# A change to a kernel

A Trainium2 kernel in Tile for eight cores. Each change is traced through the code before it is run; then its result is given, and at the end why.

## The inputs

From the reference program:

~~~python
kernel_name = 'mk_sandwich_d1_jaxref_r8_35064e'
~~~

The reference program's inputs, by name, type and shape, before any split over the cores:

~~~text
L0_attn_x: bfloat16 [8, 512, 128]
L0_attn_Wq: bfloat16 [128, 128]
L0_attn_bq: bfloat16 [128]
L0_attn_Wk: bfloat16 [128, 8]
L0_attn_bk: bfloat16 [8]
L0_attn_Wv: bfloat16 [128, 8]
L0_attn_bv: bfloat16 [8]
L0_attn_Wo: bfloat16 [128, 128]
L0_attn_bo: bfloat16 [128]
L0_ffn_Wqkv: bfloat16 [6, 128, 3072]
L0_ffn_q_scale: bfloat16 [6, 64]
L0_ffn_k_scale: bfloat16 [6, 64]
L0_ffn_Wo: bfloat16 [6, 1024, 128]
L0_ffn_ln_g: bfloat16 [6, 128]
L0_ffn_ln_b: bfloat16 [6, 128]
L0_ffn_W1: bfloat16 [6, 128, 682]
L0_ffn_b1: bfloat16 [6, 682]
L0_ffn_W2: bfloat16 [6, 341, 128]
L0_ffn_b2: bfloat16 [6, 128]
~~~

## The kernel

This version passes the check below.

~~~python
import contextlib
import ml_dtypes
import numpy as np
import concourse.bass as bass
import concourse.tile as tile
from concourse import mybir
BF = mybir.dt.bfloat16
F32 = mybir.dt.float32
ACT = mybir.ActivationFunctionType
ALU = mybir.AluOpType
AX = mybir.AxisListType
NOSYNC = mybir.DependencyInfo(mybir.DependencyClass.NoSync, mybir.DependencyReason.DATA)
S = 512
D = 128
NB = 4
DEPTH = 6
HID = 341
ORDER = (
    "M00 k0 S00 k1 S01 k2 k3 PP0 S10 k4 V00 k5 S11 k6 PP1 V01 k7 A0 A1 A2 A3 q0 V10 T0 q1 V11 W0 B0 b0 T1 W1 B1 b1 prep L0 vm0 L1 w vm1 w G B2 b2 B3 ve0 ve1 w w H b3 F vm2 vm3 w R0 R2 R1 R3 Z ve2 ve3 kp"
).split()
XNAMES = "M00 S00 S01 PP0 S10 V00 S11 PP1 V01 V10 T0 V11 W0 T1 W1 L0 L1 G H F Z".split()
LN2_15 = float(15.0 * np.log(2.0))
def input_shard_spec():
    return {"L0_attn_x": (("core_a", "core_b", "hbm"), None, None)}
def _tables():
    half = np.arange(0, 64, 2, dtype=np.float64)
    inv = 1.0 / 10000.0 ** (half / 64)
    t = np.arange(S, dtype=np.float64)
    ang = inv[:, None] * t[None, :]
    base = (half + 0.4 * 64) / (1.4 * 64)
    scale = base[:, None] ** ((t[None, :] - S // 2) / 16.0)
    c, s = np.cos(ang), np.sin(ang)
    rep = lambda a: np.concatenate([a] * 4, 0)
    sg = lambda a: np.concatenate([-a, a, -a, a], 0)
    return np.stack([rep(c * scale), sg(s * scale), rep(c / scale), sg(s / scale)], 1).astype(ml_dtypes.bfloat16)
def _consts():
    k = np.arange(128)[:, None]
    q = np.arange(128)[None, :]
    ident = np.eye(128)
    band = np.where((q >= k) & (q <= k + 32), 0.0, -1e30)
    caus = np.where(q >= k, 0.0, -1e30)
    prev = np.full((128, 128), -1e30)
    r = np.arange(32)
    prev[96:128, 0:32] = np.where(r[None, :] <= r[:, None], 0.0, -1e30)
    cm = np.eye(128) - 1.0 / 128
    on = np.full((128, 128), 1.0 / 128)
    sel = np.zeros((128, 16, 32))
    for c in range(16):
        sel[0:64, c, c] = 1
        sel[64:128, c, 16 + c] = 1
    rm = np.zeros((128, 4))
    for p in range(128):
        rm[p, (p // 8) % 4] = 1
    b = np.concatenate([ident, band, caus, prev, cm, on, sel.reshape(128, 512)], 1)
    return b.astype(ml_dtypes.bfloat16), np.concatenate([np.eye(128), rm], 1).astype(np.float32)
class K:
    def __init__(self, tc, ins, outs):
        self.tc, self.nc, self.ins, self.outs = tc, tc.nc, ins, outs
    def load(self):
        nc, tc, I = self.nc, self.tc, self.ins
        cp = self.cp
        cb_np, cf_np = _consts()
        self.x_tok = cp.tile([128, NB, D], BF, name="x_tok")
        nc.sync.dma_start(self.x_tok[:], I["L0_attn_x"][0].rearrange("(b p) d -> p b d", p=128))
        cb = cp.tile([128, 6 * 128 + 512], BF, name="cb")
        nc.sync.dma_start(cb[:], nc.inline_tensor(cb_np, name="cbd")[:])
        cf = cp.tile([128, 132], F32, name="cf")
        nc.gpsimd.dma_start(cf[:], nc.inline_tensor(cf_np, name="cfd")[:])
        self.cb = cb
        v = lambda i: cb[:, 128 * i : 128 * (i + 1)]
        self.ident, self.band, self.caus, self.prevm, self.cm, self.on128 = [v(i) for i in range(6)]
        self.sel = cb[:, 768:1280].rearrange("p (c r) -> p c r", r=32)
        self.identf = cf[:, 0:128]
        self.rm = cf[:, 128:132]
        self.wq0 = cp.tile([128, 128], BF, name="wq0")
        nc.sync.dma_start(self.wq0[:], I["L0_attn_Wq"][:])
        self.wk0 = cp.tile([128, 16, 8], BF, name="wk0")
        self.wkv = cp.tile([128, 16], BF, name="wkv")
        nc.sync.dma_start(self.wkv[:, 0:8], I["L0_attn_Wk"][:])
        nc.sync.dma_start(self.wkv[:, 8:16], I["L0_attn_Wv"][:])
        self.wo0 = cp.tile([128, 128], BF, name="wo0")
        nc.sync.dma_start(self.wo0[:], I["L0_attn_Wo"][:])
        rows = cp.tile([1, 128 + 128 + 8 + 8], BF, name="rows0")
        nc.gpsimd.dma_start(rows[:, 0:128], I["L0_attn_bq"][:][None, :])
        nc.gpsimd.dma_start(rows[:, 128:256], I["L0_attn_bo"][:][None, :])
        nc.gpsimd.dma_start(rows[:, 256:264], I["L0_attn_bk"][:][None, :])
        nc.gpsimd.dma_start(rows[:, 264:272], I["L0_attn_bv"][:][None, :])
        self.bq0, self.bo0, self.bk0, self.bv0 = rows[:, 0:128], rows[:, 128:256], rows[:, 256:264], rows[:, 264:272]
        self.ones_row = cp.tile([1, 512], BF, name="ones_row")
        nc.vector.memset(self.ones_row[:], 1.0)
        self.onesf = cp.tile([128, 1], F32, name="onesf")
        nc.vector.memset(self.onesf[:], 1.0)
        self.eps = cp.tile([128, 2], F32, name="eps")
        nc.vector.memset(self.eps[:, 0:1], 1e-5)
        nc.vector.memset(self.eps[:, 1:2], LN2_15)
        self.vaug = []
        for i in range(6):
            t = cp.tile([128, 16, 65], BF, name=f"vaug{i}")
            nc.gpsimd.memset(t[:, :, 64:65], 1.0)
            self.vaug.append(t)
        self.v0 = cp.tile([128, NB, 9], BF, name="v0")
        nc.gpsimd.memset(self.v0[:, :, 8:9], 1.0)
        self.tab0 = cp.tile([128, 4, S], BF, name="tab0")
        nc.gpsimd.dma_start(self.tab0[:], nc.inline_tensor(_tables(), name="tabd")[:])
        qs = cp.tile([128, 4, DEPTH], BF, name="qs")
        for j, nm in ((0, "L0_ffn_q_scale"), (2, "L0_ffn_k_scale")):
            a = I[nm].rearrange("l d -> d l")
            for hh in (0, 64):
                nc.gpsimd.dma_start(qs[hh : hh + 64, j, :], a[:])
                nc.gpsimd.dma_start(qs[hh : hh + 32, j + 1, :], a[32:64])
                nc.gpsimd.dma_start(qs[hh + 32 : hh + 64, j + 1, :], a[0:32])
        self.qs_bf = qs
        self.qs = cp.tile([128, 4, DEPTH], F32, name="qsf")
        gb = cp.tile([128, 3, DEPTH], BF, name="gb")
        for j, nm in enumerate(("L0_ffn_ln_g", "L0_ffn_ln_b", "L0_ffn_b2")):
            nc.gpsimd.dma_start(gb[:, j, :], I[nm].rearrange("l d -> d l"))
        self.gb = gb
        self.gbf = cp.tile([128, 3, DEPTH], F32, name="gbf")
        self.wqkv, self.wo, self.w1, self.w2, self.b1 = {}, {}, {}, {}, {}
        for l in range(DEPTH):
            self.load_layer(l)
        self.wk_rep = cp.tile([128, 16, 8], BF, name="wk_rep")
        nc.vector.tensor_copy(self.wk_rep[:], self.wkv[:, None, 0:8].to_broadcast([128, 16, 8]))
        self.bk_rep = cp.tile([1, 16, 8], BF, name="bk_rep")
        nc.vector.tensor_copy(self.bk_rep[:], self.bk0[:, None, :].to_broadcast([1, 16, 8]))
    def load_wqkv(self, l):
        if l < DEPTH:
            w = self.wqp.tile([128, 3072], BF, name="wqkv")
            self.nc.sync.dma_start(w[:], self.ins["L0_ffn_Wqkv"][l])
            self.wqkv[l] = w
    def load_layer(self, l):
        if l >= DEPTH:
            return
        nc, I, wl = self.nc, self.ins, self.wl
        if l < 3:
            self.load_wqkv(l)
        wo = wl.tile([128, 8, 128], BF, name="wo")
        nc.sync.dma_start(wo[:], I["L0_ffn_Wo"][l].rearrange("(c p) d -> p c d", p=128))
        w1 = wl.tile([128, 2, 384], BF, name="w1")
        nc.gpsimd.memset(w1[:, :, HID:384], 0.0)
        nc.sync.dma_start(w1[:, :, 0:HID], I["L0_ffn_W1"][l].rearrange("p (g h) -> p g h", g=2))
        w2 = wl.tile([128, 3, 128], BF, name="w2")
        nc.gpsimd.memset(w2[64:128, 2, :], 0.0)
        nc.sync.dma_start(w2[:, 0:2, :], I["L0_ffn_W2"][l, 0:256].rearrange("(c p) d -> p c d", p=128))
        nc.sync.dma_start(w2[0 : HID - 256, 2, :], I["L0_ffn_W2"][l, 256:HID])
        b1 = wl.tile([1, 2, 384], BF, name="b1")
        nc.gpsimd.memset(b1[:], 0.0)
        nc.sync.dma_start(b1[:, :, 0:HID], I["L0_ffn_b1"][l].rearrange("(o g h) -> o g h", o=1, g=2))
        self.wo[l], self.w1[l], self.w2[l], self.b1[l] = wo, w1, w2, b1
    def scale_prep(self):
        self.nc.gpsimd.tensor_copy(self.qs[:], self.qs_bf[:])
        self.nc.gpsimd.tensor_copy(self.gbf[:], self.gb[:])
    def layer_tab(self, l):
        nc = self.nc
        tab = self.tp.tile([128, 4, S], BF, name="tab")
        for j in range(4):
            nc.gpsimd.tensor_scalar(tab[:, j, :], self.tab0[:, j, :], self.qs[:, j, l : l + 1], None, ALU.mult)
        return tab
    def ffn_prep(self):
        nc = self.nc
        pt = self.qp()[:].rearrange("p a t -> p (a t)")[:, 0 : DEPTH * 6].rearrange("p (l g c) -> p l g c", g=2, c=3)
        first = True
        for l in range(DEPTH):
            w1 = self.w1[l]
            for g in range(2):
                for c in range(3):
                    hs = slice(128 * c, 128 * c + 128)
                    nc.tensor.matmul(pt[:, l, g, c : c + 1], w1[:, g, hs], self.gb[:, 1, l : l + 1], start=first, stop=False, skip_group_check=True)
                    nc.tensor.matmul(pt[:, l, g, c : c + 1], self.b1[l][:, g, hs], self.ones_row[:, 0:1], start=False, stop=True, skip_group_check=True)
                    first = False
        b1g = self.cp.tile([128, DEPTH, 2, 3], F32, name="b1g")
        nc.vector.tensor_copy(b1g[:], pt)
        for l in range(DEPTH):
            w1 = self.w1[l]
            nc.vector.tensor_scalar(w1[:], w1[:], self.gbf[:, 0, l : l + 1], None, ALU.mult)
        return b1g
    def qp(self):
        return self.qpool.tile([128, 2, 256], F32, name="qp")
    def bigp(self, name="big"):
        return self.big.tile([128, 8, 128], F32, name="big")
    def sm(self, shape, dt):
        return self.small.tile(shape, dt, name="sm")
    def ln_tok(self, src, name):
        nc = self.nc
        st = self.wp.tile([128, 6], F32, name="st")
        mv = self.wp.tile([128, 2], F32, name="mv")
        rs = self.wp.tile([128, 2], F32, name="rs")
        nc.vector.bn_stats(st[:], src)
        nc.vector.bn_aggr(mv[:], st[:])
        self.exp_act(rs[:, 0:1], mv[:, 1:2], ACT.Ln, bias=self.eps[:, 0:1])
        self.exp_act(rs[:, 1:2], rs[:, 0:1], ACT.Exp, scale=-0.5)
        return mv, rs
    def attn0_pre(self):
        nc = self.nc
        big = lambda: self.bigp()
        xnT = self.ap.tile([128, S], BF, name="xnT")
        tp = self.sm([128, NB, 128], BF)
        for b in range(NB):
            mv, rs = self.ln_tok(self.x_tok[:, b, :], "a")
            xn = self.wp.tile([128, 128], BF, name="xn")
            nc.vector.tensor_scalar(xn[:], self.x_tok[:, b, :], mv[:, 0:1], rs[:, 1:2], ALU.subtract, ALU.mult)
            nc.tensor.transpose(tp[:, b, :], xn[:], self.ident)
        nc.vector.tensor_copy(xnT[:], tp[:].rearrange("p b t -> p (b t)"))
        qp = self.sm([128, S], F32)
        nc.tensor.matmul(qp[:], self.wq0[:], xnT[:], start=True, stop=False)
        nc.tensor.matmul(qp[:], self.bq0, self.ones_row[:], start=False, stop=True)
        qT = self.ap.tile([128, S], BF, name="qT")
        nc.scalar.copy(qT[:], qp[:])
        kp = self.sm([128, S], F32)
        nc.tensor.matmul(kp[:], self.wk_rep[:].rearrange("p a b -> p (a b)"), xnT[:], start=True, stop=False)
        nc.tensor.matmul(kp[:], self.bk_rep[:].rearrange("p a b -> p (a b)"), self.ones_row[:], start=False, stop=True)
        kz = self.ap.tile([128, 4, S], BF, name="kz")
        for v in range(4):
            nc.vector.tensor_scalar(kz[:, v, :], kp[:], self.rm[:, v : v + 1], None, ALU.mult)
        vp = self.sm([128, NB, 8], F32)
        for b in range(NB):
            nc.tensor.matmul(vp[:, b, :], xnT[:, b * 128 : (b + 1) * 128], self.wkv[:, 8:16], start=True, stop=False)
            nc.tensor.matmul(vp[:, b, :], self.ones_row[:, 0:128], self.bv0, start=False, stop=True)
        nc.vector.tensor_copy(self.v0[:, :, 0:8], vp[:])
        self.qT, self.kz = qT, kz
    def sub_max(self, ps, mT, h0):
        for i in range(8):
            self.nc.tensor.matmul(ps[:, i, :], self.ident[:, h0 + i : h0 + i + 1].to_broadcast([128, 128]), mT[:],
                                  start=False, stop=True, skip_group_check=True)
    def neg_max_t(self, mx):
        nc = self.nc
        nm = self.wp.tile([128, 128], BF, name="nm")
        nc.vector.memset(nm[:], 0.0)
        nc.vector.tensor_scalar(nm[:, 0:16], mx, -1.0, None, ALU.mult)
        t = self.sm([128, 128], BF)
        nc.tensor.transpose(t[:], nm[:], self.ident)
        mT = self.wp.tile([128, 128], BF, name="mT")
        nc.vector.tensor_copy(mT[:], t[:])
        return mT
    def row_max0(self, qb):
        nc = self.nc
        mx = self.wp.tile([128, 5, 16], F32, name="mx0")
        for kb in range(qb + 1):
            for h0 in (0, 8):
                ps = self.bigp()
                if kb == qb:
                    for a in range(2):
                        nc.tensor.matmul(ps[:, 4 * a : 4 * a + 4, :], self.caus, self.ident[:, None, :].to_broadcast([128, 4, 128]),
                                         start=True, stop=False, skip_group_check=True)
                for v in range(4):
                    for a in range(2):
                        g = h0 // 4 + a
                        nc.tensor.matmul(ps[:, 4 * a + v, :], self.qT[32 * g : 32 * g + 32, qb * 128 : qb * 128 + 128], self.kz[32 * g : 32 * g + 32, v, kb * 128 : kb * 128 + 128],
                                         start=(kb != qb and v == 0), stop=True, skip_group_check=True)
                nc.vector.tensor_reduce(mx[:, kb, h0 : h0 + 8], ps[:], axis=AX.X, op=ALU.max)
        nc.vector.tensor_reduce(mx[:, 4, :], mx[:, 0 : qb + 1, :].rearrange("p k h -> p h k"), axis=AX.X, op=ALU.max)
        return self.neg_max_t(mx[:, 4, :])
    def attn0_block(self, qb):
        nc = self.nc
        qT, kz, x1 = self.qT, self.kz, self.x1
        sc = 1.0 / float(np.sqrt(8.0).astype(np.float32))
        P = {}
        mT = self.row_max0(qb) if self.safe else None
        for kb in [qb] + list(range(qb)):
            if qb == 2 and kb != qb:
                P[kb] = self.pp.tile([128, 2, 2, 4, 128], BF, name="P")[:].rearrange("p u a c t -> p (u a c) t")
            else:
                P[kb] = self.p0p.tile([128, 16, 128], BF, name="P0")[:]
            for h0 in (0, 8):
                ps = self.bigp()
                if kb == qb:
                    for a in range(2):
                        nc.tensor.matmul(ps[:, 4 * a : 4 * a + 4, :], self.ident, self.caus[:, None, :].to_broadcast([128, 4, 128]),
                                         start=True, stop=False, skip_group_check=True)
                for v in range(4):
                    for a in range(2):
                        g = h0 // 4 + a
                        nc.tensor.matmul(ps[:, 4 * a + v, :], kz[32 * g : 32 * g + 32, v, kb * 128 : kb * 128 + 128], qT[32 * g : 32 * g + 32, qb * 128 : qb * 128 + 128],
                                         start=(kb != qb and v == 0), stop=True, skip_group_check=True)
                if self.safe:
                    self.sub_max(ps, mT, h0)
                self.exp_act(P[kb][:, h0 : h0 + 8, :], ps[:], ACT.Exp, scale=sc)
        if True:
            o = self.sm([128, 16, 9], F32)
            for h in range(16):
                for kb in range(qb + 1):
                    nc.tensor.matmul(o[:, h, :], P[kb][:, h, :], self.v0[:, kb, :],
                                     start=(h == 0 and kb == 0), stop=(kb == qb), skip_group_check=True)
            rd = self.den0[:, qb, :]
            nc.vector.reciprocal(rd, o[:, :, 8])
            on = self.wp.tile([128, 16, 8], BF, name="on0")
            nc.vector.tensor_tensor(on[:], o[:, :, 0:8], rd[:, :, None].to_broadcast([128, 16, 8]), ALU.mult)
            ot = self.sm([128, 128], BF)
            nc.tensor.transpose(ot[:], on[:].rearrange("p a b -> p (a b)"), self.ident)
            oT = self.wp.tile([128, 128], BF, name="oT0")
            nc.vector.tensor_copy(oT[:], ot[:])
            ap = self.sm([128, 128], F32)
            nc.tensor.matmul(ap[:], oT[:], self.wo0[:], start=True, stop=False)
            nc.tensor.matmul(ap[:], self.ones_row[:, 0:128], self.bo0, start=False, stop=True)
            mv, rs = self.ln_tok(ap[:], "b")
            ln = self.wp.tile([128, 128], F32, name="ln0")
            nc.vector.tensor_scalar(ln[:], ap[:], mv[:, 0:1], rs[:, 1:2], ALU.subtract, ALU.mult)
            nc.vector.tensor_tensor(x1[:, qb, :], ln[:], self.x_tok[:, qb, :], ALU.add)
            mv, rs = self.ln_tok(x1[:, qb, :], "c")
            xl = self.wp.tile([128, 128], F32, name="xl")
            nc.vector.tensor_scalar(xl[:], x1[:, qb, :], mv[:, 0:1], rs[:, 1:2], ALU.subtract, ALU.mult)
            zt = self.sm([128, 128], F32)
            nc.tensor.transpose(zt[:], xl[:], self.identf)
            nc.vector.tensor_copy(self.z[:, qb * 128 : (qb + 1) * 128], zt[:])
            self.shift(self.xs[0], qb)
    def new_xs(self):
        t = self.xp.tile([128, S + 4], BF, name="xs")
        self.nc.gpsimd.memset(t[64:128, 0:1], 0.0)
        return t
    def shift(self, xs, b, n=1):
        nc = self.nc
        lo, hi = b * 128, (b + n) * 128
        nc.gpsimd.tensor_copy(xs[0:64, lo:hi], self.z[0:64, lo:hi])
        nc.gpsimd.tensor_copy(xs[64:128, lo + 1 : hi + 1], self.z[64:128, lo:hi])
    def resid(self, ps, xs, lo, n, bias=None):
        nc = self.nc
        z = self.z
        def add(out, i0, i1, bs):
            if bias is None:
                nc.vector.tensor_tensor(out, i0, i1, ALU.add)
            else:
                nc.vector.scalar_tensor_tensor(out, i0, bs, i1, ALU.add, ALU.add)
        if xs is not None:
            for r, o in ((slice(64, 128), 1), (slice(0, 64), 0)):
                add(xs[r, lo + o : lo + o + n], ps[r, :], z[r, lo : lo + n], None if bias is None else bias[r])
        def fin():
            add(z[:, lo : lo + n], ps, z[:, lo : lo + n], bias)
        return fin
    def exp_act(self, *a, **k):
        i = self.nc.scalar.activation(*a, **k)
        self.tc.add_manual_dep(i.ins, self.exp_table.ins.name, NOSYNC, reason="act table")
        self.exps.append(i)
        return i
    def load_exp_table(self):
        t = self.nc.scalar.preload_act_table_set("natural_log_exp_and_others")
        for g in self.gelus:
            self.tc.add_manual_dep(t.ins, g.ins.name, NOSYNC, reason="act table")
        self.gelus = []
        self.exps = []
        self.exp_table = t
    def qkv(self, l, hf, xs, prep):
        nc = self.nc
        lo = hf * 256
        xb = xs[:, lo : lo + 256]
        w = self.wqkv[l]
        raw = self.rp.tile([128, 2, 8, 256], BF, name="raw")
        rt = self.rawp.tile([128, 2, 8, 256], BF, name="rt")
        self.raws[l, hf] = rt
        sw = self.rp.tile([128, 2, 8, 256], BF, name="sw")
        sq = self.sqp.tile([128, 2, 8, 256], BF, name="sq")
        rbc = self.rp.tile([128, 2, 8, 256], BF, name="rbc")
        halves = [(j, slice(4 * u, 4 * u + 4)) for j in range(2) for u in range(2)]
        tb = lambda j, i: prep[l][:, 2 * j + i, None, lo : lo + 256].to_broadcast([128, 4, 256])
        def m0(i):
            j, cs = halves[i]
            (nc.vector if l == 0 and hf == 0 else nc.gpsimd).tensor_tensor(rt[:, j, cs], raw[:, j, cs], tb(j, 0), ALU.mult)
        def m1(i):
            j, cs = halves[i]
            nc.vector.tensor_tensor(sw[:, j, cs], sw[:, j, cs], tb(j, 1), ALU.mult)
        def m2(i):
            j, cs = halves[i]
            nc.vector.tensor_tensor(rt[:, j, cs], rt[:, j, cs], sw[:, j, cs], ALU.add)
        def rm(i):
            j, cs = halves[i]
            nc.vector.tensor_tensor(rt[:, j, cs], rt[:, j, cs], rbc[:, j, cs], ALU.mult)
        vt = {}
        def v_mm(i):
            b, u = 2 * hf + i // 2, i % 2
            vt[i] = self.qp()[:].rearrange("p a t -> p (a t)")
            nc.tensor.matmul(vt[i], xs[:, b * 128 : b * 128 + 128], w[:, 2048 + 512 * u : 2560 + 512 * u], start=True, stop=True)
        def v_evac(i):
            va = self.vaug[(l * 4 + 2 * hf + i // 2) % 6]
            u = i % 2
            nc.scalar.copy(va[:, 8 * u : 8 * u + 8, 0:64], vt[i].rearrange("p (e d) -> p e d", d=64))
        def qk(j, u):
            ps = self.qp()
            for c in range(2):
                k = j * 8 + 2 * u + c
                nc.tensor.matmul(ps[:, c, :], w[:, k * 128 : (k + 1) * 128], xb, start=True, stop=True)
            rg = raw[:, j, 2 * u : 2 * u + 2, :]
            i = 4 * j + u
            (nc.vector.tensor_copy if i in (2, 4, 6) else nc.scalar.copy)(rg, ps[:])
            sg = sq[:, j, 2 * u : 2 * u + 2]
            if i == 7:
                nc.scalar.activation(sg, ps[:], ACT.Square)
            else:
                nc.gpsimd.tensor_tensor(sg, rg, rg, ALU.mult)
            if u == 3:
                for g in range(4):
                    nc.sync.dma_start(sw[32 * g : 32 * g + 32, j], raw[32 * (g ^ 1) : 32 * (g ^ 1) + 32, j])
        acc = {}
        def ssq(j):
            if j == 0:
                acc[0] = self.qp()[0:32, 0, :]
            for c in range(8):
                nc.tensor.matmul(acc[0], self.sel[:, j * 8 + c, :], sq[:, j, c, :], start=(j == 0 and c == 0), stop=(j == 1 and c == 7))
            if j == 0:
                return
            lr = self.wp.tile([32, 256], F32, name="lr")
            rb = self.wp.tile([32, 256], BF, name="rb")
            nc.vector.tensor_scalar(lr[:], acc[0], 1e-24, None, ALU.max)
            self.exp_act(lr[:], lr[:], ACT.Ln, scale=float(2.0**30))
            self.exp_act(rb[:], lr[:], ACT.Exp, scale=-0.5, bias=self.eps[0:32, 1:2])
            rd = self.dp.tile([32, 256], BF, name="rd")
            nc.sync.dma_start(rd[:], rb[:])
            rv = rd[:].rearrange("(h j u c) t -> h u j (c t)", h=2, j=2, u=2)
            for u in range(2):
                for hh in range(2):
                    src = rv[hh, u][None].to_broadcast([64, 2, 1024])
                    nc.sync.dma_start(rbc[64 * hh : 64 * hh + 64, :, 4 * u : 4 * u + 4].rearrange("p j c t -> p j (c t)"), src)
        def kp_part():
            if hf == 0:
                kp = self.kpp.tile([128, 8, 32], BF, name="kp")
                nc.vector.tensor_copy(kp[:], rt[:, 1, :, 224:256])
                self.kprev[l] = kp
        st = {"kp": kp_part}
        for i in range(8):
            st[f"k{i}"] = lambda i=i: qk(i // 4, i % 4)
        for i in range(4):
            st[f"A{i}"] = lambda i=i: m0(i)
            st[f"B{i}"] = lambda i=i: m1(i)
            st[f"b{i}"] = lambda i=i: m2(i)
            st[f"R{i}"] = lambda i=i: rm(i)
            st[f"vm{i}"] = lambda i=i: v_mm(i)
            st[f"ve{i}"] = lambda i=i: v_evac(i)
        for i in range(2):
            st[f"q{i}"] = lambda i=i: ssq(i)
        return st
    def layer(self, l, hf, xs_ffn, xs_next, b1g, w1g):
        nc = self.nc
        raw = self.raws[l, hf]
        lo2 = hf * 256
        bs = (2 * hf, 2 * hf + 1)
        P = {b: self.pp.tile([128, 2, 2, 4, 128], BF, name="P") for b in bs}
        PP = {b: self.pp.tile([128, 2, 8, 32], BF, name="PP") for b in bs if b > 0}
        on = {b: self.op.tile([128, 8, 2, 64], BF, name="on") for b in bs}
        def qk(b):
            s = slice((b % 2) * 128, (b % 2) * 128 + 128)
            return raw[:, 0, :, s], raw[:, 1, :, s]
        mTs = {}
        def kprev_of(b):
            return self.kprev[l][:] if b == 2 else raw[:, 1, :, 96:128]
        def row_max(b):
            q, k = qk(b)
            mx = self.wp.tile([128, 2, 2, 4], F32, name="mx")
            for u in range(2):
                ps = self.bigp()
                for hh in range(2):
                    nc.tensor.matmul(ps[:, 4 * hh : 4 * hh + 4, :], self.band, self.ident[:, None, :].to_broadcast([128, 4, 128]),
                                     start=True, stop=False, skip_group_check=True)
                for cc in range(4):
                    for hh in range(2):
                        r = slice(64 * hh, 64 * hh + 64)
                        nc.tensor.matmul(ps[:, 4 * hh + cc, :], q[r, 4 * u + cc, :], k[r, 4 * u + cc, :],
                                         start=False, stop=True, skip_group_check=True)
                nc.vector.tensor_reduce(mx[:, u].rearrange("p a c -> p (a c)"), ps[:], axis=AX.X, op=ALU.max)
            if b > 0:
                kprev = kprev_of(b)
                pv = self.bigp()[:].rearrange("p (a c) t -> p a (c t)", a=2)[0:32, :, 0:256].rearrange("p a (c t) -> p a c t", c=8)
                for hh in range(2):
                    nc.tensor.matmul(pv[:, hh], self.prevm[96:128, 0:32], self.ident[96:128, None, 96:128].to_broadcast([32, 8, 32]),
                                     start=True, stop=False, skip_group_check=True, tile_position=(96, 0))
                for c in range(8):
                    for hh in range(2):
                        r = slice(64 * hh, 64 * hh + 64)
                        nc.tensor.matmul(pv[:, hh, c, :], q[r, c, 0:32], kprev[r, c, :], start=False, stop=True,
                                         skip_group_check=True, tile_position=(64 * hh, 0))
                mp = self.wp.tile([32, 2, 2, 4], F32, name="mp")
                for hh in range(2):
                    nc.vector.tensor_reduce(mp[:, hh].rearrange("p u c -> p (u c)"), pv[:, hh], axis=AX.X, op=ALU.max)
                nc.vector.tensor_tensor(mx[0:32], mx[0:32], mp[:].rearrange("p a u c -> p u a c"), ALU.max)
            mTs[b] = self.neg_max_t(mx[:].rearrange("p u a c -> p (u a c)"))
        def mask():
            ps = self.bigp()
            for hh in range(2):
                nc.tensor.matmul(ps[:, 4 * hh : 4 * hh + 4, :], self.ident, self.band[:, None, :].to_broadcast([128, 4, 128]),
                                 start=True, stop=False, skip_group_check=True)
            return ps
        def score(b, u, ps=None):
            q, k = qk(b)
            if self.safe and u == 0:
                row_max(b)
            if ps is None:
                ps = mask()
            for cc in range(4):
                for hh in range(2):
                    r = slice(64 * hh, 64 * hh + 64)
                    nc.tensor.matmul(ps[:, 4 * hh + cc, :], k[r, 4 * u + cc, :], q[r, 4 * u + cc, :],
                                     start=False, stop=True, skip_group_check=True)
            if self.safe:
                self.sub_max(ps, mTs[b], 8 * u)
            self.exp_act(P[b][:, u].rearrange("p a c t -> p (a c) t"), ps[:], ACT.Exp, scale=8.0)
        def prev(b):
            if b == 0:
                return
            q, _ = qk(b)
            kprev = kprev_of(b)
            pv = [self.sm([128, 8, 32], F32)[96:128] for _ in range(2)]
            for hh in range(2):
                nc.tensor.matmul(pv[hh], self.ident[96:128, 96:128], self.prevm[96:128, None, 0:32].to_broadcast([32, 8, 32]),
                                 start=True, stop=False, skip_group_check=True, tile_position=(96, 96))
            for c in range(8):
                for hh in range(2):
                    r = slice(64 * hh, 64 * hh + 64)
                    nc.tensor.matmul(pv[hh][:, c, :], kprev[r, c, :], q[r, c, 0:32], start=False, stop=True,
                                     skip_group_check=True, tile_position=(64 * hh, 96))
            if self.safe:
                for c in range(8):
                    for hh in range(2):
                        h = 8 * (c // 4) + 4 * hh + c % 4
                        nc.tensor.matmul(pv[hh][:, c, :], self.ident[:, h : h + 1].to_broadcast([128, 32]), mTs[b][:, 0:32], start=False, stop=True,
                                         skip_group_check=True, tile_position=(0, 96))
            for hh in range(2):
                self.exp_act(PP[b][96:128, hh], pv[hh], ACT.Exp, scale=8.0)
        def pvm(b, u):
            va = self.vaug[(l * 4 + b) % 6]
            vprev = self.vaug[(l * 4 + b - 1) % 6]
            o = self.bigp()
            for hh in range(2):
                for cc in range(4):
                    h = 8 * u + 2 * cc + hh
                    nc.tensor.matmul(o[:, 4 * hh + cc, 0:65], P[b][:, u, hh, cc, :], va[:, h, :], start=(cc == 0), stop=(b == 0), skip_group_check=True)
            if b > 0:
                for hh in range(2):
                    for cc in range(4):
                        h = 8 * u + 2 * cc + hh
                        nc.tensor.matmul(o[0:32, 4 * hh + cc, 0:65], PP[b][96:128, hh, 4 * u + cc, :], vprev[96:128, h, :],
                                         start=False, stop=True, skip_group_check=True, tile_position=(96, 0))
            rd2 = self.den[:, l, b, u, :]
            nc.vector.reciprocal(rd2, o[:, :, 64])
            nc.vector.tensor_tensor(on[b][:, 4 * u : 4 * u + 4].rearrange("p c a d -> p a c d"),
                                    o[:, :, 0:64].rearrange("p (a c) d -> p a c d", a=2),
                                    rd2.rearrange("p (a c) -> p a c", a=2)[:, :, :, None].to_broadcast([128, 2, 4, 64]), ALU.mult)
        oT = {}
        def tr(b):
            ot = self.sm([128, 8, 128], BF)
            for c in range(8):
                nc.tensor.transpose(ot[:, c, :], on[b][:, c].rearrange("p a d -> p (a d)"), self.ident)
            oT[b] = self.op.tile([128, 8, 128], BF, name="oT")
            nc.scalar.copy(oT[b][:], ot[:])
        def wo(b):
            wp = self.sm([128, 128], F32)
            for c in range(8):
                nc.tensor.matmul(wp[:], self.wo[l][:, c, :], oT[b][:, c, :], start=(c == 0), stop=(c == 7))
            self.resid(wp[:], xs_ffn, b * 128, 128)()
        b0, b1 = bs
        ps = mask()
        yield
        score(b0, 0, ps)
        yield
        score(b0, 1)
        yield
        prev(b0)
        yield
        score(b1, 0)
        yield
        pvm(b0, 0)
        yield
        score(b1, 1)
        yield
        prev(b1)
        yield
        pvm(b0, 1)
        yield
        pvm(b1, 0)
        yield
        tr(b0)
        yield
        pvm(b1, 1)
        yield
        wo(b0)
        yield
        tr(b1)
        yield
        wo(b1)
        yield
        xb = xs_ffn[:, lo2 : lo2 + 256]
        d = self.sm([128, 2, 256], F32)
        nc.tensor.matmul(d[:, 0], self.cm, xb, start=True, stop=True)
        ds = self.wp.tile([128, 256], BF, name="ds")
        nc.scalar.activation(ds[:], d[:, 0], ACT.Square)
        yield
        nc.tensor.matmul(d[:, 1], self.on128, ds[:], start=True, stop=True)
        r = self.wp.tile([128, 256], F32, name="lnr")
        self.exp_act(r[:], d[:, 1], ACT.Ln, bias=self.eps[:, 0:1])
        self.exp_act(r[:], r[:], ACT.Exp, scale=-0.5)
        xn = self.fp.tile([128, 256], BF, name="xnf")
        nc.vector.tensor_tensor(xn[:], d[:, 0], r[:], ALU.mult)
        yield
        pg = {}
        for g in (1, 0):
            pg[g] = self.bigp()[:].rearrange("p (c a) t -> p c (a t)", a=2)
            for c in range(3):
                nc.tensor.matmul(pg[g][:, c, :], w1g[:, g, 128 * c : 128 * c + 128], xn[:], start=True, stop=True)
        ge = self.fp.tile([128, 3, 256], BF, name="ge")
        hm = self.fp.tile([128, 3, 256], BF, name="hm")
        for c in range(3):
            self.gelus.append(nc.scalar.activation(ge[:, c], pg[1][:, c, :], ACT.Gelu, bias=b1g[:, 1, c : c + 1]))
        self.load_exp_table()
        yield
        for c in range(3):
            nc.vector.scalar_tensor_tensor(hm[:, c], pg[0][:, c, :], b1g[:, 0, c : c + 1], ge[:, c], ALU.add, ALU.mult)
        yield
        o = self.sm([128, 256], F32)
        for c in range(3):
            nc.tensor.matmul(o[:], self.w2[l][:, c, :], hm[:, c, :], start=(c == 0), stop=(c == 2))
        fin = self.resid(o[:], xs_next, lo2, 256, self.gbf[:, 2, l : l + 1])
        yield
        fin()
        yield
    def warm(self):
        t = self.sm([128, 512], F32)
        self.nc.tensor.matmul(t[:], self.ident, self.cb[:, 768:1280], start=True, stop=True)
    def final(self, hf):
        nc = self.nc
        for i in range(2):
            t = self.sm([128, 128], F32)
            nc.tensor.transpose(t[:], self.z[:, hf * 256 : hf * 256 + 256].rearrange("p (t i) -> p i t", i=2)[:, i], self.identf)
            mv, rs = self.ln_tok(t[:], "f")
            ln = self.wp.tile([128, 128], F32, name="lnf")
            nc.vector.tensor_scalar(ln[:], t[:], mv[:, 0:1], rs[:, 1:2], ALU.subtract, ALU.mult)
            nc.vector.tensor_tensor(self.y[:, hf, i, :], ln[:], self.x1s[:, hf, i, :], ALU.add)
    def regroup_x1(self):
        nc = self.nc
        d = self.dp.tile([S, D], F32, name="x1d")
        nc.sync.dma_start(d[:].rearrange("(b p) d -> p b d", p=128), self.x1[:])
        nc.sync.dma_start(self.x1s[:], d[:].rearrange("(h p i) d -> p h i d", h=2, i=2))
    def check(self):
        nc = self.nc
        st = self.cp.tile([128, 8], F32, name="chk")
        ds = (self.den[:].rearrange("p l b u h -> p (l b u h)"), self.den0[:].rearrange("p b h -> p (b h)"))
        for i, d in enumerate(ds):
            nc.vector.tensor_reduce(st[:, i : i + 1], d, axis=AX.X, op=ALU.min)
            nc.vector.tensor_reduce(st[:, 2 + i : 3 + i], d, axis=AX.X, op=ALU.max)
        nc.vector.tensor_scalar(st[:, 4:6], st[:, 0:2], 1e-30, None, ALU.is_lt)
        nc.vector.tensor_scalar(st[:, 6:8], st[:, 2:4], 1e30, None, ALU.is_gt)
        bad = self.sm([1, 4], F32)
        nc.tensor.matmul(bad[:], self.onesf[:], st[:, 4:8], start=True, stop=True)
        self.flag = self.cp.tile([1, 1], mybir.dt.int32, name="flag")
        nc.vector.tensor_reduce(self.flag[:], bad[:], axis=AX.X, op=ALU.max)
    def compute(self):
        prep, xs_ffn = {}, {}
        self.raws = {}
        def prepare(l):
            if l < DEPTH:
                prep[l] = self.layer_tab(l)
                xs_ffn[l] = self.new_xs()
                if l + 1 < DEPTH:
                    xs_attn[l + 1] = self.new_xs()
        def start(l, hf):
            return self.qkv(l, hf, xs_attn[l], prep) if l < DEPTH else {}
        self.load_exp_table()
        self.xs = {0: self.new_xs()}
        xs_attn = self.xs
        self.attn0_pre()
        self.attn0_block(0)
        self.attn0_block(1)
        self.scale_prep()
        prepare(0)
        st = start(0, 0)
        steps = [ch for ch in ORDER if ch in st]
        early = [ch for ch in steps if ch[0] in "kAq" and ch != "kp"]
        for ch in early:
            st[ch]()
        self.attn0_block(2)
        self.attn0_block(3)
        for ch in steps:
            if ch not in early:
                st[ch]()
        b1g = self.ffn_prep()
        self.regroup_x1()
        E = mybir.EngineType
        with contextlib.nullcontext() if self.safe else self.tc.manual_schedule(engines={E.PE, E.Activation, E.DVE, E.Pool}):
            for l in range(DEPTH):
                for hf in range(2):
                    x = self.layer(l, hf, xs_ffn[l], xs_attn.get(l + 1), b1g[:, l], self.w1[l])
                    y = start(l, 1) if hf == 0 else start(l + 1, 0)
                    for ch in ORDER:
                        if ch in XNAMES:
                            next(x)
                            if l == DEPTH - 1 and hf == 1 and not self.safe:
                                if ch == "T0":
                                    self.final(0)
                                elif ch == "L0":
                                    self.check()
                        elif ch in y:
                            y[ch]()
                        elif ch == "w":
                            if not self.safe:
                                self.warm()
                        elif ch == "prep" and hf == 0:
                            prepare(l + 1)
                            self.load_wqkv(l + 3)
        if self.safe:
            self.final(0)
        self.final(1)
def kernel(tc, ins, outs):
    nc = tc.nc
    k = K(tc, ins, outs)
    out = outs[0]
    with contextlib.ExitStack() as es:
        P = lambda name, bufs, **kw: es.enter_context(tc.tile_pool(name=name, bufs=bufs, **kw))
        k.cp = P("consts", 1)
        k.big = P("big", 2, space=bass.MemoryType.PSUM)
        k.qpool = P("qp", 2, space=bass.MemoryType.PSUM)
        k.small = P("small", 2, space=bass.MemoryType.PSUM)
        k.dp = P("dr", 4, space=bass.MemoryType.DRAM)
        k.wl = P("wl", DEPTH)
        k.wqp = P("wqp", 3)
        k.tp = P("tp", 2)
        k.xp = P("xp", 5)
        k.wp = P("wp", 2)
        k.kpp = P("kpp", 3)
        k.fp = P("fp", 2)
        k.load()
        k.z = k.cp.tile([128, S], F32, name="z")
        k.x1 = k.cp.tile([128, NB, 128], F32, name="x1")
        k.x1s = k.cp.tile([128, 2, 2, 128], F32, name="x1s")
        k.y = k.cp.tile([128, 2, 2, 128], BF, name="y")
        k.den0 = k.cp.tile([128, NB, 16], F32, name="den0")
        k.den = k.cp.tile([128, DEPTH, NB, 2, 8], F32, name="den")
        k.gelus, k.exps, k.kprev = [], [], {}
        k.safe = False
        k.ap = P("ap", 1)
        k.p0p = P("p0p", 4)
        W = lambda name, bufs: tc.tile_pool(name=name, bufs=bufs)
        with W("rp", 1) as k.rp, W("pp", 2) as k.pp, W("rawp", 2) as k.rawp, W("sqp", 1) as k.sqp, W("op", 2) as k.op:
            k.compute()
            unsafe = nc.values_load(k.flag[:], min_val=0, max_val=128)
            with tc.If(unsafe > 0):
                k.safe = True
                for l in range(DEPTH):
                    k.load_layer(l)
                k.compute()
            every = k.rawp.tile([128, 2, 8, 256], BF, name="rt")[:].rearrange("p a b t -> p (a b t)").rearrange("p (r f) -> p r f", r=8)
            with tc.collective(replica_groups=[list(range(8))], shared_outs=[every], sems=1) as cc:
                (recv,) = cc.sems
                cc.remote_dma_broadcast_einops(every, k.y[:].rearrange("p h i d -> p (h i d)"), remote_sem=recv, repeat="R p f -> S p R f")
                cc.wait_inc(recv, 16, acquire=[every])
            for r in range(8):
                nc.sync.dma_start(out=out[r].rearrange("(h p i) d -> p h (i d)", h=2, i=2), in_=every[:, r, :].rearrange("p (h f) -> p h f", h=2))
~~~

## The check

Each version is built for the chip and then run in the instruction-level simulator with its race detector on. The run must end, and the outputs must be finite and agree with the reference within bounds. A version can fail by a data race, a semaphore race, a deadlock, NaN or inf, wrong values, a read of memory that it has not written, or a refusal by the build. The simulator fills memory that was never written with NaN and refuses most reads of bytes that still belong to an earlier tile. Tile gives a tile its slot at its first write; tiles of one tag take their slots in the order in which the code first writes them, while other ready work may be reordered; a deadlock over slots is found when the kernel is built.

## Change 1, to the kernel above

~~~diff
--- before.py
+++ after.py
@@ -257,10 +257,7 @@
         P = {}
         mT = self.row_max0(qb) if self.safe else None
         for kb in [qb] + list(range(qb)):
-            if qb == 2 and kb != qb:
-                P[kb] = self.pp.tile([128, 2, 2, 4, 128], BF, name="P")[:].rearrange("p u a c t -> p (u a c) t")
-            else:
-                P[kb] = self.p0p.tile([128, 16, 128], BF, name="P0")[:]
+            P[kb] = self.p0p.tile([128, 16, 128], BF, name="P0")
             for h0 in (0, 8):
                 ps = self.bigp()
                 if kb == qb:
@@ -613,13 +610,24 @@
         self.nc.tensor.matmul(t[:], self.ident, self.cb[:, 768:1280], start=True, stop=True)
     def final(self, hf):
         nc = self.nc
+        t = self.sm([128, 2, 128], F32)
+        st = self.wp.tile([128, 2, 6], F32, name="fst")
+        mv = self.wp.tile([128, 2, 2], F32, name="fmv")
+        rs = self.wp.tile([128, 2], F32, name="frs")
         for i in range(2):
-            t = self.sm([128, 128], F32)
-            nc.tensor.transpose(t[:], self.z[:, hf * 256 : hf * 256 + 256].rearrange("p (t i) -> p i t", i=2)[:, i], self.identf)
-            mv, rs = self.ln_tok(t[:], "f")
+            nc.tensor.transpose(t[:, i], self.z[:, hf * 256 : hf * 256 + 256].rearrange("p (t i) -> p i t", i=2)[:, i], self.identf)
+        for i in range(2):
+            nc.vector.bn_stats(st[:, i], t[:, i])
+            nc.vector.bn_aggr(mv[:, i], st[:, i])
+        yield
+        self.exp_act(rs[:], mv[:, :, 1], ACT.Ln, bias=self.eps[:, 0:1])
+        self.exp_act(rs[:], rs[:], ACT.Exp, scale=-0.5)
+        yield
+        for i in range(2):
             ln = self.wp.tile([128, 128], F32, name="lnf")
-            nc.vector.tensor_scalar(ln[:], t[:], mv[:, 0:1], rs[:, 1:2], ALU.subtract, ALU.mult)
+            nc.vector.tensor_scalar(ln[:], t[:, i], mv[:, i, 0:1], rs[:, i : i + 1], ALU.subtract, ALU.mult)
             nc.vector.tensor_tensor(self.y[:, hf, i, :], ln[:], self.x1s[:, hf, i, :], ALU.add)
+        yield
     def regroup_x1(self):
         nc = self.nc
         d = self.dp.tile([S, D], F32, name="x1d")
@@ -634,10 +642,12 @@
             nc.vector.tensor_reduce(st[:, 2 + i : 3 + i], d, axis=AX.X, op=ALU.max)
         nc.vector.tensor_scalar(st[:, 4:6], st[:, 0:2], 1e-30, None, ALU.is_lt)
         nc.vector.tensor_scalar(st[:, 6:8], st[:, 2:4], 1e30, None, ALU.is_gt)
+        yield
         bad = self.sm([1, 4], F32)
         nc.tensor.matmul(bad[:], self.onesf[:], st[:, 4:8], start=True, stop=True)
         self.flag = self.cp.tile([1, 1], mybir.dt.int32, name="flag")
         nc.vector.tensor_reduce(self.flag[:], bad[:], axis=AX.X, op=ALU.max)
+        yield
     def compute(self):
         prep, xs_ffn = {}, {}
         self.raws = {}
@@ -679,10 +689,10 @@
                         if ch in XNAMES:
                             next(x)
                             if l == DEPTH - 1 and hf == 1 and not self.safe:
-                                if ch == "T0":
-                                    self.final(0)
-                                elif ch == "L0":
-                                    self.check()
+                                if ch == "S00":
+                                    chk = self.check()
+                                elif ch in ("G", "F"):
+                                    next(chk)
                         elif ch in y:
                             y[ch]()
                         elif ch == "w":
@@ -691,9 +701,8 @@
                         elif ch == "prep" and hf == 0:
                             prepare(l + 1)
                             self.load_wqkv(l + 3)
-        if self.safe:
-            self.final(0)
-        self.final(1)
+        for _ in zip(self.final(0), self.final(1)):
+            pass
 def kernel(tc, ins, outs):
     nc = tc.nc
     k = K(tc, ins, outs)
@@ -727,7 +736,7 @@
         with W("rp", 1) as k.rp, W("pp", 2) as k.pp, W("rawp", 2) as k.rawp, W("sqp", 1) as k.sqp, W("op", 2) as k.op:
             k.compute()
             unsafe = nc.values_load(k.flag[:], min_val=0, max_val=128)
-            with tc.If(unsafe > 0):
+            with tc.If(unsafe > 0, preferred_fallthrough_block=False):
                 k.safe = True
                 for l in range(DEPTH):
                     k.load_layer(l)
~~~

### Trace

1. The diff, in order.
 - `attn0_block`: every `P[kb]` is now a `p0p` tile, tag `P0`, 4 bufs; block 2 no longer borrows `pp` tag `P`; the `[:]` is dropped.
 - `final` becomes a generator with three yields. It uses one `sm` tile `[128, 2, 128]` F32 and new `wp` tags `fst`, `fmv`, `frs`.
 - `check` becomes a generator with two yields: statistics, then `bad` and `flag`.
 - `compute`: `chk` is created at S00 and advanced at G and F; the `final(0)` call at T0 is gone; both finals are zipped at the end.
 - `tc.If` gains `preferred_fallthrough_block=False`.

2. `P0` slots. First writes by block: qb 0 takes tile 1, qb 1 takes 2-3, qb 2 takes 4-6, qb 3 takes 7-10. Can four slots starve? Tile 5 waits for tile 1, whose last reader is block 0's `nc.tensor.matmul(o[:, h, :], P[kb][:, h, :], ...)`, traced long before. Tile 7 waits for a tile of block 1, and tiles 8-10 wait for block 2's tiles 4-6. Block 3 holds exactly four live tiles, and its own PV needs no fifth. No cycle exists. Uses are `P[kb][:, h0 : h0 + 8, :]` and `P[kb][:, h, :]`; a tile object takes such indices as `ps[:, i, :]` does, and shape `[128, 16, 128]` matches both.

3. Tag `P` in `pp` now has only the layer's two tiles. Removing the two early users takes away waits that existed only for slot reuse; no data passed through them.

4. `final`, shapes. `t` is 2·128·4 = 1024 bytes, half of a 2 KiB bank, and fits the `sm` slot. Transpose i=0 writes columns 0-127 and i=1 writes 128-255. Does the second transpose harm the first? The Trainium skill's PSUM page says that a `first_mm` write clears bits over the bank, not data, and nothing accumulates here. `bn_stats(st[:, i], t[:, i])` follows both transposes in the code, and Tile orders VectorE against TensorE within one tensor's bank.

5. `final`, operands. `st[:, i]` is `[128, 6]` and `mv[:, i]` is `[128, 2]`, as in `ln_tok`. `mv[:, :, 1]` is `[128, 2]` with step 2 and holds both variances; both elements were written by `bn_aggr` before the yield. Ln writes `rs[:]` `[128, 2]`, and Exp overwrites it in place with scale -0.5, giving rstd for each i. `tensor_scalar` takes `mv[:, i, 0:1]` and `rs[:, i : i + 1]`, both F32 `[128, 1]`, so the two scalars share a dtype. Mean and rstd stand in the right places; `rs[:, 1:2]` has correctly become column i.

6. The zip. Trips: final(0) stage 1, final(1) stage 1; stage 2 of each; stage 3 of each. On the fourth trip final(0) raises StopIteration and the zip ends; final(1) already stands at its third yield, past its writes to `y`. Is any half of `y` missed? No: `y[:, 0, i]` and `y[:, 1, i]` are written for i=0 and 1. Both `t` tiles are live at once, needing 2 `sm` slots of 2, with no third `sm` tile between. `fst`, `fmv`, `frs` need two each and have two. `lnf` has four tiles over two slots, each read by the add just after it.

7. Timing of `final(0)`. Half 0 of `z` is last changed by `fin()` at l=5, hf=0; nothing in hf=1 writes its columns 0-255. Moving the read later leaves it unchanged. `x1s` is filled by `regroup_x1` before the layers.

8. Activation tables. The exps in both finals call `exp_act`, which ties them to `self.exp_table`, replaced at G of l=5, hf=1 by a load that itself depends on the preceding gelus. The final exps therefore follow the last load.

9. `check`, progress. At S00 `chk = self.check()` runs no body. At G, after `next(x)`, the first `next(chk)` computes the `den` statistics. Is `den` complete? The last write is `pvm(b1, 1)` at V11, which ORDER places before W1, L0, L1 and G. At F the second `next(chk)` emits `bad`, the matmul and `self.flag`, then stops at its second yield. S00, G and F each appear once in ORDER, so there are exactly two advances, and `flag` exists before `nc.values_load`. In the safe pass none of this runs, and none of it is needed.

10. `sm` slots around F, under the manual schedule. At F `o` takes one slot and lives until `fin()` at Z. `d` was last read by the `xn` multiply at L1, and earlier warms have no reader. `bad` takes the other slot. The next `w` calls `warm`, needing a third tile. Does PE stall for ever? `bad` is freed by the `flag` reduce, emitted on VectorE before `w`. If the slot of `o` were the one chosen instead, it would be freed by `fin()`, which waits for the `o` matmuls, already ahead on PE. VectorE order is the statistics, `hm`, `flag`, `fin`; `bad` needs only the statistics. Neither choice closes a cycle.

11. Space, in padded bytes. consts 33248, wl 35328, wqp 18432, tp 8192, xp 5280, wp 12864, kpp 1536, fp 7168, ap 6144, p0p 16384, rp 24576, pp 10240, rawp 16384, sqp 8192, op 8192: 212160. The new tags add 2·(64+32+32) = 256, making 212416. The Trainium skill's SBUF page gives about 208 KiB usable, about 212,800 bytes, so about 400 bytes remain. PSUM stays at 4+2+2 = 8 banks.

12. The `If` keyword. The printed lines do not show what the builder does with `preferred_fallthrough_block`. Its name concerns which block follows inline; the condition, body and written tiles are the same. The verdict does not rest on it.

13. Weighing. No unwritten read, missing write or slot cycle was found. The riskiest new access is the `bad` tile at F beside live `o`, with `w` behind it; the `flag` reduce emitted before `w` closes it. SBUF is tight but fits. The forecast is a pass, with the `If` keyword and the narrow space margin as remaining doubts.

Verdict before the run: it passes the check (chance of passing: 86 in 100).

### Result

The version passed the check.

## Why change 1 passed

A near version deadlocked:

~~~text
concourse.bass_interp.DeadlockException: Deadlock detected!
Tile sm_5134 (needed by I-5136, InstMatmult from kernel.py::500) is waiting for a slot of tag 'sm' (without tag= or offset=, a tile's tag is its name) of pool 'small' (bufs=2); all of that tag's slots are held by sm_5080, sm_5133.
If the tiles on a line above must be live at the same time, raise bufs= for their tag or give some of them another tag.
Core 0, ins I-5137, InstMatmult from kernel.py::505 deadlocked waiting for instruction I-5136, InstMatmult from kernel.py::500 to start in instruction I-5137
[cut]
~~~

From that version to this one:

~~~diff
--- before.py
+++ after.py
@@ -258,8 +258,5 @@
         mT = self.row_max0(qb) if self.safe else None
         for kb in [qb] + list(range(qb)):
-            if qb == 2 and kb != qb:
-                P[kb] = self.pp.tile([128, 2, 2, 4, 128], BF, name="P")[:].rearrange("p u a c t -> p (u a c) t")
-            else:
-                P[kb] = self.p0p.tile([128, 16, 128], BF, name="P0")[:]
+            P[kb] = self.p0p.tile([128, 16, 128], BF, name="P0")
             for h0 in (0, 8):
                 ps = self.bigp()
@@ -694,7 +691,5 @@
                             if l == DEPTH - 1 and hf == 1 and not self.safe:
                                 if ch == "S00":
-                                    fin, chk = self.final(0), self.check()
-                                if ch in ("PP0", "V10", "W0"):
-                                    next(fin)
+                                    chk = self.check()
                                 elif ch in ("G", "F"):
                                     next(chk)
@@ -707,7 +702,6 @@
                             prepare(l + 1)
                             self.load_wqkv(l + 3)
-        for hf in range(0 if self.safe else 1, 2):
-            for _ in self.final(hf):
-                pass
+        for _ in zip(self.final(0), self.final(1)):
+            pass
 def kernel(tc, ins, outs):
     nc = tc.nc
~~~

The likeliest place for a break is the two-slot tag `sm`. Each `final` holds its `t = self.sm([128, 2, 128], F32)` through three stages, from the transposes to the last `tensor_scalar`. Here both generators run in `zip(self.final(0), self.final(1))` after the layer loop. Two `t` tiles fill two slots, nothing between the stages asks for a third, and the VectorE work that frees them needs no later matmul.

The near version ran `next(fin)` at "PP0", "V10" and "W0" of the last half-layer, inside `manual_schedule`. `t` then stayed live from PP0 to W0. PP1 lies between, and `prev(b1)` takes two tiles: `pv = [self.sm([128, 8, 32], F32)[96:128] for _ in range(2)]`. The message fits: sm_5080 is likely `t`, sm_5133 likely `pv[0]`, and sm_5134 likely `pv[1]`, needed by I-5136. `pv[0]` is freed by an `exp_act` that needs the score matmuls behind I-5136, such as I-5137. `t` is freed only at W0, after VectorE work of `pvm` that needs later matmuls too.

The deciding rule comes from the message: tiles of one tag that are live together may not exceed `bufs`.

The `bad` tile at F also closes: its `flag` reduce is traced before the next `warm`.

On a chip. No chip run of this version is shown, and a pass in the simulator leaves that open.

The trace in hindsight. The forecast was right. Step 6 decided it: two `t` tiles on two `sm` slots, "with no third `sm` tile between". Step 10 closes the other `sm` risk, `bad` beside `o`. Step 11's total of 212416 bytes recounts correctly, as do the ten `P0` tiles of step 2. Step 12 left the builder's handling of `preferred_fallthrough_block` unseen; the result settles that the build takes the keyword and that SBUF fits. Whether the safe arm was ever entered is not shown by the result.

To carry over. When work is split into stages interleaved with a manually ordered stream, list every tile it holds across a stage boundary. Count, between its first write and its last read, how many tiles of that tag the other stream needs live at once, against `bufs`.
